# Edge-key construction folded into one 64-row matmul over four PSUM banks, with the GAT weight products and the h evacuation rescheduled

A Trainium2 kernel in raw Bass, reviewed for correctness before it was run.

## The reference

~~~python
import numpy as np
import jax
import jax.numpy as jnp
def _softmax(x, axis=-1):
    return jax.nn.softmax(x, axis=axis)
def _gelu(x):
    return jax.nn.gelu(x, approximate=True)
def _silu(x):
    return jax.nn.silu(x)
def _sigmoid(x):
    return jax.nn.sigmoid(x)
def _layernorm(x, axis=-1, eps=1e-05):
    m = jnp.mean(x, axis=axis, keepdims=True)
    v = jnp.var(x, axis=axis, keepdims=True)
    return (x - m) / jnp.sqrt(v + eps)
def _scatter_add(tgt, idx, src, axis=0):
    return tgt.at[idx].add(src)
def _segment_sum(src, seg, n):
    return jax.ops.segment_sum(src, seg, n)
kernel_name = 'mk_gnn_resnorm_d2_gnn_r32_5c9825'
def setup_inputs(seed: int=0):
    np.random.seed(seed)
    _w = jnp.asarray
    def _rec_inputs():
        import jax
        import jax.numpy as jnp
        _gk = jax.random.key(seed)
        x = -0.0005963 + 1.001 * jax.random.normal(jax.random.fold_in(_gk, 1), (96, 1024), jnp.float32)
        _s = jax.random.randint(jax.random.fold_in(_gk, 2), (1536,), 0, 96, jnp.int32)
        _d = jax.random.randint(jax.random.fold_in(_gk, 3), (1536,), 0, 96, jnp.int32)
        _loop = jnp.arange(96, dtype=jnp.int32)
        src = jnp.concatenate([_s, _d, _loop])
        dst = jnp.concatenate([_d, _s, _loop])
        _o = jnp.argsort(dst, stable=True)
        src = src[_o]
        dst = dst[_o]
        edge_type_5 = jax.random.randint(jax.random.fold_in(_gk, 13), (3168,), 0, 5, jnp.int32)
        return (x, src, dst, edge_type_5)
    x, src, dst, edge_type_5 = _rec_inputs()
    def _L0_gnn_setup():
        import jax, jax.numpy as jnp
        import numpy as np
        N = 96
        E = 3072
        IN_F = 1024
        OUT_F = 1024
        H = 16
        D = OUT_F // H
        NUM_ETYPES = 4
        def _build_mask(edge_index, edge_type, edge_type_weights, dtype):
            src, dst = (edge_index[0], edge_index[1])
            w = jax.nn.softplus(edge_type_weights)
            mask = jnp.full((N, N), -jnp.inf, dtype=dtype)
            mask = mask.at[src, dst].set(w[edge_type - 1])
            diag = jnp.diagonal(mask)
            idx = jnp.arange(N)
            mask = mask.at[idx, idx].set(jnp.where(jnp.isneginf(diag), w[3], diag))
            return mask
        key = jax.random.key(seed)
        ks = jax.random.split(key, 20)
        p = lambda k, shape: jax.random.normal(k, shape, dtype=jnp.float32) * 0.02
        return {'x': jax.random.normal(ks[0], (N, IN_F), dtype=jnp.float32), 'edge_index': jax.random.randint(ks[1], (2, E), 0, N), 'edge_type': jax.random.randint(ks[2], (E,), 1, NUM_ETYPES + 1), 'edge_type_weights': jnp.ones((NUM_ETYPES,), jnp.float32) + 0.1 * jax.random.normal(ks[3], (NUM_ETYPES,), dtype=jnp.float32), 'wq': p(ks[4], (OUT_F, IN_F)), 'bq': p(ks[5], (OUT_F,)), 'wk': p(ks[6], (OUT_F, IN_F)), 'bk': p(ks[7], (OUT_F,)), 'wv': p(ks[8], (OUT_F, IN_F)), 'bv': p(ks[9], (OUT_F,)), 'wiq': p(ks[10], (OUT_F, OUT_F)), 'biq': p(ks[11], (OUT_F,)), 'wik': p(ks[12], (OUT_F, OUT_F)), 'bik': p(ks[13], (OUT_F,)), 'wiv': p(ks[14], (OUT_F, OUT_F)), 'biv': p(ks[15], (OUT_F,)), 'wo': p(ks[16], (OUT_F, OUT_F)), 'bo': p(ks[17], (OUT_F,))}
    _L0_gnn_all = _L0_gnn_setup()
    _L0_gnn_in = {k: v for k, v in _L0_gnn_all.items() if k in ('edge_type_weights', 'wq', 'bq', 'wk', 'bk', 'wv', 'bv', 'wiq', 'biq', 'wik', 'bik', 'wiv', 'biv', 'wo', 'bo')}
    del _L0_gnn_all
    def _L1_gnn_setup():
        import jax, jax.numpy as jnp
        import numpy as np
        NEG_SLOPE = 0.1
        EPS = 1e-05
        key = jax.random.key(seed)
        k1, k2, k3, k4, k5 = jax.random.split(key, 5)
        N, E, DIN, DOUT = (10000, 5000, 1024, 1024)
        x = jax.random.normal(k1, (N, DIN), dtype=jnp.float32)
        W = jax.random.normal(k2, (DIN, DOUT), dtype=jnp.float32) * 0.02
        a = jax.random.normal(k3, (1, 2 * DOUT), dtype=jnp.float32) * 0.02
        src = jax.random.randint(k4, (E,), 0, N, dtype=jnp.int64)
        dst = jax.random.randint(k5, (E,), 0, N, dtype=jnp.int64)
        return {'x': x, 'W': W, 'a': a, 'src': src, 'dst': dst}
    _L1_gnn_all = _L1_gnn_setup()
    _L1_gnn_in = {k: v for k, v in _L1_gnn_all.items() if k in ('W', 'a')}
    del _L1_gnn_all
    return {'x': x, 'src': src, 'dst': dst, 'edge_type_5': edge_type_5, 'L0_gnn_edge_type_weights': _L0_gnn_in['edge_type_weights'], 'L0_gnn_wq': _L0_gnn_in['wq'], 'L0_gnn_bq': _L0_gnn_in['bq'], 'L0_gnn_wk': _L0_gnn_in['wk'], 'L0_gnn_bk': _L0_gnn_in['bk'], 'L0_gnn_wv': _L0_gnn_in['wv'], 'L0_gnn_bv': _L0_gnn_in['bv'], 'L0_gnn_wiq': _L0_gnn_in['wiq'], 'L0_gnn_biq': _L0_gnn_in['biq'], 'L0_gnn_wik': _L0_gnn_in['wik'], 'L0_gnn_bik': _L0_gnn_in['bik'], 'L0_gnn_wiv': _L0_gnn_in['wiv'], 'L0_gnn_biv': _L0_gnn_in['biv'], 'L0_gnn_wo': _L0_gnn_in['wo'], 'L0_gnn_bo': _L0_gnn_in['bo'], 'L1_gnn_W': _L1_gnn_in['W'], 'L1_gnn_a': _L1_gnn_in['a']}
def reference(x, src, dst, edge_type_5, L0_gnn_edge_type_weights, L0_gnn_wq, L0_gnn_bq, L0_gnn_wk, L0_gnn_bk, L0_gnn_wv, L0_gnn_bv, L0_gnn_wiq, L0_gnn_biq, L0_gnn_wik, L0_gnn_bik, L0_gnn_wiv, L0_gnn_biv, L0_gnn_wo, L0_gnn_bo, L1_gnn_W, L1_gnn_a):
    import jax
    import jax.numpy as jnp
    def _L0_gnn_ref(x, edge_index, edge_type, edge_type_weights, wq, bq, wk, bk, wv, bv, wiq, biq, wik, bik, wiv, biv, wo, bo):
        import jax, jax.numpy as jnp
        import numpy as np
        N = 96
        E = 3072
        IN_F = 1024
        OUT_F = 1024
        H = 16
        D = OUT_F // H
        NUM_ETYPES = 4
        def _build_mask(edge_index, edge_type, edge_type_weights, dtype):
            src, dst = (edge_index[0], edge_index[1])
            w = jax.nn.softplus(edge_type_weights)
            mask = jnp.full((N, N), -jnp.inf, dtype=dtype)
            mask = mask.at[src, dst].set(w[edge_type - 1])
            diag = jnp.diagonal(mask)
            idx = jnp.arange(N)
            mask = mask.at[idx, idx].set(jnp.where(jnp.isneginf(diag), w[3], diag))
            return mask
        q = x @ wq.T + bq
        k = x @ wk.T + bk
        v = x @ wv.T + bv
        q2 = (q @ wiq.T + biq).reshape(N, H, D).transpose(1, 0, 2)
        k2 = (k @ wik.T + bik).reshape(N, H, D).transpose(1, 0, 2)
        v2 = (v @ wiv.T + biv).reshape(N, H, D).transpose(1, 0, 2)
        mask = _build_mask(edge_index, edge_type, edge_type_weights, x.dtype)
        scale = 1.0 / np.sqrt(D).astype(np.float32)
        scores = jnp.einsum('hnd,hmd->hnm', q2, k2) * scale + mask[None]
        attn = jax.nn.softmax(scores, axis=-1)
        out = jnp.einsum('hnm,hmd->hnd', attn, v2)
        out = out.transpose(1, 0, 2).reshape(N, OUT_F)
        return out @ wo.T + bo
    def _L1_gnn_ref(x, W, a, src, dst):
        import jax, jax.numpy as jnp
        import numpy as np
        NEG_SLOPE = 0.1
        EPS = 1e-05
        N = x.shape[0]
        d = W.shape[1]
        h = x @ W
        a_l, a_r = (a[0, :d], a[0, d:])
        al = h @ a_l
        ar = h @ a_r
        e = jnp.exp(-jax.nn.leaky_relu(al[src] + ar[dst], negative_slope=NEG_SLOPE))
        rowsum = jax.ops.segment_sum(e, src, num_segments=N)
        h_prime = jax.ops.segment_sum(e[:, None] * h[dst], src, num_segments=N)
        h_prime = h_prime / (rowsum[:, None] + EPS)
        return jax.nn.elu(h_prime)
    edge_index = jnp.stack([src, dst])
    x = _layernorm(x + _L0_gnn_ref(x, edge_index, edge_type_5, L0_gnn_edge_type_weights, L0_gnn_wq, L0_gnn_bq, L0_gnn_wk, L0_gnn_bk, L0_gnn_wv, L0_gnn_bv, L0_gnn_wiq, L0_gnn_biq, L0_gnn_wik, L0_gnn_bik, L0_gnn_wiv, L0_gnn_biv, L0_gnn_wo, L0_gnn_bo), axis=-1)
    x = _layernorm(x + _L1_gnn_ref(x, L1_gnn_W, L1_gnn_a, src, dst), axis=-1)
    return x
_drawn_inputs = setup_inputs
def setup_inputs(seed=0):
    import zlib
    import numpy as np
    out = dict(_drawn_inputs(seed))
    spreads = {}
    factors = {'L0_gnn_edge_type_weights': 42.054,
     'L0_gnn_wq': 6.761,
     'L0_gnn_bq': 8.0,
     'L0_gnn_wk': 6.74,
     'L0_gnn_bk': 64.0,
     'L0_gnn_bv': 6.031,
     'L0_gnn_wiq': 6.834,
     'L0_gnn_biq': 21.342,
     'L0_gnn_wik': 6.785,
     'L0_gnn_bik': 64.0,
     'L0_gnn_biv': 3.845}
    for name, (base, spread) in spreads.items():
        noise = np.random.default_rng([zlib.crc32(name.encode()), seed]).standard_normal(out[name].shape)
        drawn = base * np.exp(spread * noise) if base else spread * noise
        out[name] = jnp.asarray(drawn.astype(out[name].dtype))
    for name, factor in factors.items():
        out[name] = (out[name] * factor).astype(out[name].dtype)
    return out
~~~

## The kernel before

This version passed the check below.

Parts that the change does not touch are left out, as marked.

~~~python
import concourse.bass as bass
from concourse import mybir
from contextlib import ExitStack
def build(nc, x, src, dst, edge_type_5, etw, wq, bq, wk, bk, wv, bv, wiq, biq, wik, bik, wiv, biv, wo, bo,
          gat_w, gat_a, out):
    f32, bf16, i32 = mybir.dt.float32, mybir.dt.bfloat16, mybir.dt.int32
    ALU, ACT, AX = mybir.AluOpType, mybir.ActivationFunctionType, mybir.AxisListType
    N, F = x.shape
    P = 128
    KC = F // P
    HEADS, HD = 16, F // 16
    HALF = F // 2
    SCALE = HD ** -0.5
    EC = 32
    EP = src.shape[0] // EC
    EG = 4
    WARM_UP = (8, 4)
    NEG = -1.0e30
    EPS = 1e-5
    TR = 256
    TPM = F // TR
    NRAW, NWT = 6, 6
    STREAM = [wq, wk, wiq, wik, wv, wiv, wo]
    TILES = TPM * len(STREAM)
    T_WQ, T_WK, T_WIQ, T_WIK, T_WV, T_WIV, T_WO = [TPM * m for m in range(7)]
    BANDED_OUT = (T_WQ, T_WK, T_WV, T_WO)
    GAT_W_AFTER = (T_WIV + 1, T_WIV + 3, T_WO + 1, T_WO + 3)
    HALVED_LOADS = 1
# ... lines 29 to 31 left out
    with ctx:
        def sb(name, shape, dt=f32):
            return ctx.enter_context(nc.sbuf_tensor(name, shape, dt))
        def ps(name):
            return ctx.enter_context(nc.psum_tensor(name, [P, 512], f32))
        def sem(name):
            return ctx.enter_context(nc.semaphore(name))
# ... lines 39 to 54 left out
        wsum = sb("wsum", [P, F])
        wa = sb("wa", [P, 2, KC])
        wa_sum = sb("wa_sum", [P, 2])
        wa_prod = sb("wa_prod", [P, F])
        ones = sb("ones", [P, N])
        mean_rows = sb("mean_rows", [P, N])
        logit_parts = sb("logit_parts", [N, 4])
        ident = sb("ident", [P, P])
        NB = 7
        bias_rows = sb("bias_rows", [NB * KC, P])
        biasT = sb("biasT", [P, NB * KC])
        small = sb("small", [P, 256])
        edge_rows_i = sb("edge_rows_i", [EC, 3, EP], i32)
        edge_rows = sb("edge_rows", [EC, 3, EP])
        edge_rows_b = sb("edge_rows_b", [EC, 2, EP], bf16)
        edge_cols = sb("edge_cols", [EP, 3, EC])
        edge_work = sb("edge_work", [EP, 5, EC])
        times_n = sb("times_n", [EC, EP], bf16)
        times_1 = sb("times_1", [EC, EP], bf16)
        later = sb("later", [EP, EP])
        node_ids = sb("node_ids", [EP, N])
        chunk_base = sb("chunk_base", [EP, EC])
        diag3 = sb("diag3", [N, N])
        latest_g = sb("latest_g", [N, EC // EG, N])
        latest = sb("latest", [N, N])
        latest_i = sb("latest_i", [N, N], i32)
        mask = sb("mask", [N, N])
        mask_part = sb("mask_part", [N, N])
        countT = sb("countT", [N, N])
        absentT = sb("absentT", [N, N])
        etw_all = sb("etw_all", [N, 4])
        etw_a = sb("etw_a", [N, 4])
        etw_soft = sb("etw_soft", [N, 4])
        gz = sb("gz", [N, 5, N])
        region = gat_w_sb[:, :, :].rearrange("p k n -> p (k n)").bitcast(bf16)
        key_src = region[0:EC, 0:EC * EP]
        key_dst = region[0:EC, EC * EP:2 * EC * EP]
        at = 2 * EC * EP
        src_hot = region[0:EP, at:at + EC * N].rearrange("p (c n) -> p c n", c=EC)
        dst_hot = region[0:EP, at + EC * N:at + 2 * EC * N].rearrange("p (c n) -> p c n", c=EC)
        dst_val = region[0:EP, at + 2 * EC * N:at + 3 * EC * N].rearrange("p (c n) -> p c n", c=EC)
        x_band = scratch[0:N, :]
        junk = scratch
        oT = qT
        yT = vT
        x1 = x_nodes
        h = v2
        elu_e = mixed
        elu_r = gat_a_all[0:N, 0, :]
        y2 = probs[:, :, :].rearrange("p h n -> p (h n)")[:, 0:F]
# ... lines 105 to 111 left out
        x_in, bias_in, natural_in = sem("x_in"), sem("bias_in"), sem("natural_in")
        edge_in, etw_in = sem("edge_in"), sem("etw_in")
        first_in = [[sem(f"first_in{tile}{j}") for j in range(2)] for tile in range(HALVED_LOADS)]
        gat_w_in = [sem(f"gat_w_in{g}") for g in range(4)]
# ... lines 116 to 145 left out
        STAT, AGG, VEPS, RSTD, NEGM, MHALF = 0, 24, 26, 27, 28, 29
        ROWSUM, ROWINV, NMAX, DOTS, AL, INV = 32, 48, 64, 80, 84, 86
        def col(c, w=1, p=N):
            return small[0:p, c:c + w]
        PIECES = (slice(0, HALF), slice(HALF, HALF + TR), slice(HALF + TR, F))
# ... lines 151 to 156 left out
        HEADS_OF = [[hh for hh in range(HEADS) if bank_of(hh) == b] for b in range(4)]
        HEAD_ORDER = [hh for b in range(4) for hh in HEADS_OF[b]]
# ... lines 159 to 162 left out
        def _(sp):
# ... lines 164 to 188 left out
            def load_gat_w(g):
                if g == 0:
                    sp.wait_ge(count_psum, 1)
                    sp.wait_ge(latest_psum, EC // EG)
                gw = gat_w.rearrange("(a k b) n -> a b k n", a=4, k=KC)
                for a in range(4):
# ... lines 195 to 209 left out
        def _(pool):
            links = [0]
            def link(ins):
                links[0] += 1
                ins.then_inc(pool_chain, 1)
                pool.wait_ge(pool_chain, links[0])
            link(nc.gpsimd.memset(ident[:, :], 0.0))
            nc.gpsimd.affine_select(out=ident[:, :], in_=ident[:, :], compare_op=ALU.not_equal, fill=1.0,
                                    base=0, pattern=[[-1, P]], channel_multiplier=1).then_inc(ident_ready, 1)
            for m, b in enumerate((bq, bk, bv, bo)):
                pool.dma_start(bias_rows[KC * m:KC * m + KC, :].rearrange("k (a d) -> k a d", a=4),
                               b.rearrange("(a k d) -> k a d", a=4, k=KC)).then_inc(bias_in, 16)
            for g in range(2):
                pool.dma_start(bias_rows[KC * 6 + 4 * g:KC * 6 + 4 * g + 4, :]
                               .rearrange("k (a d) -> k a d", a=4),
                               biv.rearrange("(g a k d) -> g k a d", g=2, a=4, k=4)[g]
                               ).then_inc(bias_in, 16)
            pool.dma_start(etw_all[:, :], etw.rearrange("(o n) -> o n", o=1).to_broadcast([N, 4])
                           ).then_inc(etw_in, 16)
            link(nc.gpsimd.memset(later[:, :], 1.0))
            link(nc.gpsimd.memset(diag3[:, :], 0.0))
            nc.gpsimd.memset(ones[:, :], 1.0)
            nc.gpsimd.memset(small[:, MHALF:MHALF + 1], -0.5)
            nc.gpsimd.memset(times_n[:, :], float(N))
            nc.gpsimd.memset(times_1[:, :], 1.0)
            nc.gpsimd.iota(node_ids[:, :], pattern=[[1, N]], base=0, channel_multiplier=0,
                           allow_small_or_imprecise_dtypes=True)
            nc.gpsimd.iota(chunk_base[:, :], pattern=[[4, EC]], base=3, channel_multiplier=0,
                           allow_small_or_imprecise_dtypes=True)
            nc.gpsimd.affine_select(out=later[:, :], in_=later[:, :], compare_op=ALU.is_gt, fill=0.0,
                                    base=0, pattern=[[1, EP]], channel_multiplier=-1)
            nc.gpsimd.affine_select(out=diag3[:, :], in_=diag3[:, :], compare_op=ALU.not_equal, fill=3.0,
                                    base=0, pattern=[[-1, N]], channel_multiplier=1).then_inc(pool_const, 1)
            pool.wait_ge(edge_in, 48)
            nc.gpsimd.tensor_copy(edge_rows[:, :, :], edge_rows_i[:, :, :]).then_inc(edge_conv, 1)
            link(nc.gpsimd.tensor_copy(edge_rows_b[:, :, :], edge_rows_i[:, 0:2, :]))
            for k, place in enumerate((key_src, key_dst)):
                nc.gpsimd.affine_select(out=place.rearrange("p (c e) -> p c e", c=EC),
                                        in_=edge_rows_b[:, k:k + 1, :].to_broadcast([EC, EC, EP]),
                                        compare_op=ALU.is_equal, fill=0.0, base=0,
                                        pattern=[[1, EC], [0, EP]], channel_multiplier=-1
                                        ).then_inc(keys_placed, 1)
            pool.wait_ge(edge_cols_ready, 1)
            pool.wait_ge(pool_const, 1)
            for k, hot in enumerate((src_hot, dst_hot)):
                link(nc.gpsimd.tensor_tensor(hot, node_ids[:, :].rearrange("p (c n) -> p c n", c=1)
                                        .to_broadcast([EP, EC, N]),
                                        edge_cols[:, k, :].rearrange("p (c n) -> p c n", n=1)
                                        .to_broadcast([EP, EC, N]), ALU.subtract))
                nc.gpsimd.tensor_scalar(hot, hot, 0.0, None, ALU.is_equal).then_inc(hot_ready, 1)
            pool.wait_ge(hot_ready, 2)
            pool.wait_ge(kept_ready, 1)
            nc.gpsimd.tensor_tensor(dst_val, dst_hot,
                                    edge_work[:, 4, :].rearrange("p (c n) -> p c n", n=1)
                                    .to_broadcast([EP, EC, N]), ALU.mult).then_inc(val_ready, 1)
            pool.dma_start(gat_a_all[:, :, :].rearrange("p a n -> p (a n)"), gat_a.to_broadcast([P, 2 * F])
                           ).then_inc(gat_a_in, 16)
            pool.wait_ge(gat_a_in, 16)
            for g in range(4):
                pool.wait_ge(gat_w_in[g], 64)
                for k in (2 * g, 2 * g + 1):
                    if k:
                        pool.wait_ge(wa1_ready, k)
                    nc.gpsimd.tensor_tensor(wa_prod[:, :], gat_w_sb[:, k, :], gat_a_all[:, 1, :], ALU.mult
                                            ).then_inc(wa_prod_ready, 1)
                    if k == 0:
# ... lines 276 to 282 left out
            for turn in range(2):
                pool.wait_ge(var_ready, turn + 1)
                nc.gpsimd.tensor_tensor(col(RSTD), col(VEPS), col(MHALF), ALU.pow).then_inc(rstd_ready, 1)
        @block.scalar
        def _(act):
            links = [0]
            def link(ins):
                links[0] += 1
                ins.then_inc(act_chain, 1)
                act.wait_ge(act_chain, links[0])
            nc.scalar.preload_act_table_set("natural_log_exp_and_others")
            for g in range(2):
                act.wait_ge(xT_psum, g + 1)
                nc.scalar.activation(xT[:, 4 * g:4 * g + 4, :], misc[g][:, 0:4 * N].rearrange(
                    "p (c n) -> p c n", c=4), ACT.Copy).then_inc(xT_ready, 1)
            for m, b in enumerate((biq, bik)):
                act.dma_start(bias_rows[KC * (4 + m):KC * (5 + m), :],
                              b.rearrange("(k p) -> k p", p=P)).then_inc(natural_in, 16)
            for k, e in enumerate((src, dst, edge_type_5)):
                act.dma_start(edge_rows_i[:, k, :], e.rearrange("(c e) -> c e", c=EC)).then_inc(edge_in, 16)
            act.wait_ge(bias_psum, 1)
            nc.scalar.activation(biasT[:, :], misc[2][:, 0:NB * KC], ACT.Copy).then_inc(bias_ready, 1)
            act.wait_ge(bias_ready, 1)
            dest = {T_WQ: (qT, 0), T_WK: (kT, 1), T_WIQ: (q2T, 4), T_WIK: (k2T, 5), T_WV: (vT, 2)}
            def evacuate(tile, turn):
                act.wait_ge(tile_done, tile + 1)
                m, t = matrix_of(tile), tile % TPM
                to, brow = dest[m]
                for j in range(2):
                    chunk = 4 * j + t if m in BANDED_OUT else 2 * t + j
                    last = nc.scalar.activation(to[:, chunk, :], acc[turn % 2][:, j * N:(j + 1) * N],
                                                ACT.Identity,
                                                bias=biasT[:, KC * brow + chunk:KC * brow + chunk + 1])
                last.then_inc(acc_read, 1)
            def exps(b):
                act.wait_ge(masked_ready, b + 1)
                for hh in HEADS_OF[b]:
                    nc.scalar.activation(probs[:, hh, :], probs[:, hh, :], ACT.Exp,
                                         bias=col(NMAX + 4 * b + slot_of(hh)),
                                         accum_out=col(ROWSUM + hh)).then_inc(probs_ready, 1)
            def add_up(k):
                act.wait_ge(wa_prod_ready, k + 1)
                nc.scalar.activation(wa_prod[:, :], wa_prod[:, :], ACT.Copy, accum_out=wa[:, 1, k:k + 1]
                                     ).then_inc(wa1_ready, 1)
            for tile in range(T_WIV):
                evacuate(tile, tile)
                if tile == TPM:
                    act.wait_ge(etw_pre, 1)
                    link(nc.scalar.activation(etw_a[:, :], etw_a[:, :], ACT.Exp))
                    nc.scalar.activation(etw_a[:, :], etw_a[:, :], ACT.Ln, bias=1.0).then_inc(etw_ln, 1)
# ... lines 333 to 338 left out
            for b in range(4):
                act.wait_ge(probsT_psum, b + 1)
                nc.scalar.activation(probsT[:, 4 * b:4 * b + 4, :], quarter(misc[b], N), ACT.Copy
                                     ).then_inc(probsT_ready, 1)
            add_up(2)
            for half in range(2):
                act.wait_ge(tile_done, T_WIV + 2 * half + 2)
                nc.scalar.activation(v2[:, half * HALF:(half + 1) * HALF], wide[half][0:N, :], ACT.Copy
                                     ).then_inc(wide_read, 1)
                add_up(3 + half)
            for k in range(5, KC):
                add_up(k)
            act.wait_ge(mean_psum, 1)
            nc.scalar.activation(mean_rows[:, :], misc[1][:, 0:N], ACT.Copy).then_inc(mean_rows_ready, 1)
            act.wait_ge(rstd_ready, 1)
            def evacuate_h(piece):
                act.wait_ge(h_psum, piece + 1)
                cols = PIECES[piece]
                nc.scalar.activation(h[:, cols], h_banks[piece][0:N, 0:width(piece)], ACT.Copy, scale=col(RSTD)
                                     ).then_inc(h_ready, 1)
            def elu_parts(piece):
                act.wait_ge(agg_psum, piece + 1)
                cols = PIECES[piece]
                nc.scalar.activation(elu_e[:, cols], z_banks[piece][0:N, 0:width(piece)], ACT.Exp, scale=col(INV)
                                     ).then_inc(elu_done, 1)
                nc.scalar.activation(elu_r[:, cols], z_banks[piece][0:N, 0:width(piece)], ACT.Relu, scale=col(INV)
                                     ).then_inc(elu_done, 1)
            act.wait_ge(gexp_in, 1)
            nc.scalar.activation(gz[:, 2, :], gz[:, 1, :], ACT.Exp).then_inc(gexp_out, 1)
            evacuate_h(0)
            act.wait_ge(inv_ready, 1)
            elu_parts(0)
            evacuate_h(1)
            elu_parts(1)
            evacuate_h(2)
            elu_parts(2)
        @block.vector
        def _(dve):
            links = [0]
            def link(ins):
                links[0] += 1
                ins.then_inc(dve_chain, 1)
                dve.wait_ge(dve_chain, links[0])
            arrived = [0] * NRAW
            def transpose_tile(tile):
# ... lines 384 to 394 left out
                        o = wt[:, to, :].rearrange("p (k j A b) -> p j A k b", k=KC, j=2, b=32)[:, j]
                    else:
                        i = raw[:, slot, :].rearrange("p (j c i) -> p j c i", j=2, i=256)[:, j]
                        o = wt[:, to, :].rearrange("p (k j c b) -> p j c k b", k=KC, j=2, b=32)[:, j]
                    nc.vector.transpose(o, i).then_inc(wt_ready, 1)
            def compare_keys(g):
                dve.wait_ge(keys_psum, g + 1)
                if g:
                    dve.wait_ge(keys_compared, g)
                for j in range(EG):
                    c = EG * g + j
                    last = nc.vector.scalar_tensor_tensor(
                        out=junk[0:EP, j * EP:(j + 1) * EP], in0=misc[g % 2][0:EP, j * EP:(j + 1) * EP],
                        scalar=edge_work[:, 0, c:c + 1], in1=later[:, :], op0=ALU.is_equal, op1=ALU.mult,
                        accum_out=edge_work[:, 1, c:c + 1])
                last.then_inc(keys_compared, 1)
            def read_latest(g):
                dve.wait_ge(latest_psum, g + 1)
                nc.vector.tensor_reduce(latest_g[:, g, :], misc[g % 4][0:N, 0:EG * N].rearrange(
                    "p (c n) -> p n c", c=EG), AX.X, ALU.max).then_inc(latest_read, 1)
            def build_mask():
                dve.wait_ge(latest_read, EC // EG)
                link(nc.vector.tensor_reduce(latest[:, :], latest_g[:, :, :].rearrange("p g n -> p n g"),
                                             AX.X, ALU.max))
                link(nc.vector.tensor_tensor(latest[:, :], latest[:, :], diag3[:, :], ALU.max))
# ... lines 420 to 423 left out
                nc.vector.scalar_tensor_tensor(out=etw_soft[:, :], in0=etw_all[:, :], scalar=0.0,
                                               in1=etw_a[:, :], op0=ALU.max, op1=ALU.add)
                link(nc.vector.tensor_scalar(mask[:, :], latest[:, :], 2.5, NEG, ALU.is_lt, ALU.mult))
                for w in range(4):
                    link(nc.vector.tensor_scalar(gz[:, 0, :], mask_part[:, :], float(w),
# ... lines 429 to 445 left out
            def statistics(parts):
# ... lines 447 to 451 left out
                link(nc.vector.bn_aggr(col(AGG, 2), small[0:N, STAT:STAT + 6 * count]))
                nc.vector.tensor_scalar(col(VEPS), col(AGG + 1), EPS, None, ALU.add).then_inc(var_ready, 1)
            dve.wait_ge(x_in, 16)
            nc.vector.tensor_copy(x_band[:, :].rearrange("p (k a d) -> p a k d", k=KC, a=4),
                                  x_nodes[:, :].rearrange("p (a k d) -> p a k d", k=KC, a=4)
                                  ).then_inc(x_band_ready, 1)
            transpose_tile(0)
            def products_with_a(ks):
                for k in ks:
                    dve.wait_ge(gat_w_in[k // 2], 64)
                    if k:
                        dve.wait_ge(wa_ready, k)
                    nc.vector.scalar_tensor_tensor(
                        out=junk[:, :], in0=gat_w_sb[:, k, :], scalar=1.0, in1=gat_a_all[:, 0, :],
                        op0=ALU.mult, op1=ALU.mult, accum_out=wa[:, 0, k:k + 1]).then_inc(wa_ready, 1)
            def divide_mix(g):
                dve.wait_ge(mix_psum, g + 1)
# ... lines 469 to 471 left out
                for e in range(2):
                    nc.vector.tensor_tensor(to[:, e], heads[:, e], inv[:, e].to_broadcast([N, 4, 2, 32]),
                                            ALU.mult).then_inc(mixed_ready, 1)
            def evacuate_oT(g):
                dve.wait_ge(oT_psum, g + 1)
                nc.vector.tensor_tensor(
                    oT[:, 4 * g:4 * g + 4, :], misc[g][:, 0:4 * N].rearrange("p (c n) -> p c n", c=4),
                    biasT[:, 6 * KC + 4 * g:6 * KC + 4 * g + 4].rearrange("p (c n) -> p c n", n=1)
                    .to_broadcast([P, 4, N]), ALU.add).then_inc(oT_ready, 1)
            def residual_1(b):
                dve.wait_ge(tile_done, T_WO + 2 * b + 2)
                for i in range(4):
                    chunk = 4 * (i % 2) + 2 * b + i // 2
                    nc.vector.scalar_tensor_tensor(
                        out=yT[:, chunk, :], in0=misc[2 + b][:, i * N:(i + 1) * N],
                        scalar=biasT[:, 3 * KC + chunk:3 * KC + chunk + 1], in1=xT[:, chunk, :],
                        op0=ALU.add, op1=ALU.add).then_inc(yT_ready, 1)
            def edge_columns():
                dve.wait_ge(etw_in, 16)
                nc.vector.scalar_tensor_tensor(out=etw_a[:, :], in0=etw_all[:, :], scalar=-1.0,
                                               in1=etw_all[:, :], op0=ALU.mult, op1=ALU.min).then_inc(etw_pre, 1)
                dve.wait_ge(edge_psum, 1)
                nc.vector.tensor_copy(edge_cols[:, :, :], misc[3][0:EP, 0:3 * EC].rearrange(
                    "p (k c) -> p k c", k=3)).then_inc(edge_cols_ready, 1)
                dve.wait_ge(edge_cols_ready, 1)
                dve.wait_ge(pool_const, 1)
                nc.vector.scalar_tensor_tensor(out=edge_work[:, 0, :], in0=edge_cols[:, 0, :], scalar=float(N),
                                               in1=edge_cols[:, 1, :], op0=ALU.mult, op1=ALU.add)
                link(nc.vector.tensor_scalar(edge_work[:, 2, :], edge_cols[:, 2, :], 0.0, 4.0, ALU.is_equal,
                                             ALU.mult))
                link(nc.vector.tensor_tensor(edge_work[:, 2, :], edge_work[:, 2, :], edge_cols[:, 2, :], ALU.add))
                link(nc.vector.tensor_tensor(edge_work[:, 3, :], edge_work[:, 2, :], chunk_base[:, :], ALU.add))
            for tile in range(1, TILES):
                transpose_tile(tile)
                if tile == T_WO + 1:
                    dve.wait_ge(probs_ready, HEADS)
                    link(nc.vector.reciprocal(col(ROWINV, HEADS), col(ROWSUM, HEADS)))
                    divide_mix(0)
                    evacuate_oT(0)
                if tile == 2:
                    edge_columns()
                    dve.wait_ge(xT_ready, 2)
                if 5 <= tile < 9:
                    compare_keys(2 * (tile - 5))
                    compare_keys(2 * (tile - 5) + 1)
                if tile == 8:
                    dve.wait_ge(keys_compared, EC // EG)
                    nc.vector.scalar_tensor_tensor(out=edge_work[:, 4, :], in0=edge_work[:, 1, :],
                                                   scalar=0.5, in1=edge_work[:, 3, :], op0=ALU.is_lt,
                                                   op1=ALU.mult).then_inc(kept_ready, 1)
                if 15 <= tile < 19:
                    read_latest(2 * (tile - 15))
                    read_latest(2 * (tile - 15) + 1)
                if tile == 18:
                    dve.wait_ge(count_psum, 1)
                    nc.vector.tensor_copy(countT[:, :], wide[0][0:N, 0:N]).then_inc(count_ready, 1)
                    dve.wait_ge(count_ready, 1)
                    nc.vector.tensor_scalar(absentT[:, :], countT[:, :], 0.5, NEG, ALU.is_lt, ALU.mult)
                    build_mask()
                    dve.wait_ge(mask_ready, 1)
                if tile == T_WIV:
                    for b in range(4):
                        mask_scores(b)
            dve.wait_ge(gat_a_in, 16)
            products_with_a((0, 1))
            divide_mix(1)
            products_with_a((2,))
            evacuate_oT(1)
            products_with_a((3, 4, 5, 6, 7))
            residual_1(0)
            residual_1(1)
            dve.wait_ge(wa_ready, KC)
            dve.wait_ge(wa1_ready, KC)
            nc.vector.tensor_reduce(wa_sum[:, :], wa[:, :, :], AX.X, ALU.add).then_inc(wa_sum_ready, 1)
            dve.wait_ge(y_psum, 2)
            statistics(wide[half][0:N, :] for half in range(2))
            nc.vector.tensor_scalar(col(NEGM), col(AGG), -1.0, None, ALU.mult).then_inc(neg_mean_ready, 1)
            dve.wait_ge(dots_psum, 1)
            link(nc.vector.tensor_copy(logit_parts[:, :], misc[0][0:N, 0:4]))
            dve.wait_ge(neg_mean_ready, 1)
            link(nc.vector.scalar_tensor_tensor(out=col(DOTS, 2), in0=logit_parts[:, 2:4], scalar=col(NEGM),
                                                in1=logit_parts[:, 0:2], op0=ALU.mult, op1=ALU.add))
            dve.wait_ge(rstd_ready, 1)
            nc.vector.tensor_scalar(col(AL, 2), col(DOTS, 2), col(RSTD), None, ALU.mult
                                    ).then_inc(logits_ready, 1)
            dve.wait_ge(logits_ready, 1)
            dve.wait_ge(spread_psum, 1)
            link(nc.vector.tensor_scalar(gz[:, 0, :], misc[2][0:N, 0:N], col(AL + 1), None, ALU.add))
            link(nc.vector.scalar_tensor_tensor(out=gz[:, 3, :], in0=gz[:, 0, :], scalar=0.1,
                                                in1=gz[:, 0, :], op0=ALU.mult, op1=ALU.max))
            nc.vector.scalar_tensor_tensor(out=gz[:, 1, :], in0=gz[:, 3, :], scalar=-1.0, in1=absentT[:, :],
                                           op0=ALU.mult, op1=ALU.add).then_inc(gexp_in, 1)
            for half in range(2):
                nc.vector.tensor_scalar(
                    x1[:, :].rearrange("p (a k d) -> p k a d", a=4, k=KC)[:, 4 * half:4 * half + 4],
                    wide[half][0:N, :].rearrange("p (k a d) -> p k a d", k=4, a=4),
                    col(AGG), col(RSTD), ALU.subtract, ALU.mult).then_inc(x1_ready, 1)
            dve.wait_ge(gexp_out, 1)
            nc.vector.tensor_tensor(gz[:, 4, :], gz[:, 2, :], countT[:, :], ALU.mult).then_inc(adj_ready, 1)
            dve.wait_ge(degree_psum, 1)
            link(nc.vector.tensor_scalar(col(INV + 1), misc[1][0:N, 0:1], EPS, None, ALU.add))
# ... lines 573 to 586 left out
            for half in range(2):
                span = slice(half * HALF, (half + 1) * HALF)
                nc.vector.tensor_scalar(final[:, span], y2[:, span], col(AGG), col(RSTD), ALU.subtract,
                                        ALU.mult).then_inc(final_ready, 1)
        @block.tensor
        def _(pe):
            pe.wait_ge(ident_ready, 1)
            for _ in range(WARM_UP[0]):
                nc.tensor.matmul(misc[3][:, 0:P], ident[:, :], ident[:, :], start=True, stop=True)
            pe.wait_ge(x_band_ready, 1)
            for k in range(KC):
                last = nc.tensor.transpose(misc[k // 4][:, (k % 4) * N:(k % 4 + 1) * N], x_band[:, k * P:(k + 1) * P],
                                           ident[0:N, 0:N])
                if k % 4 == 3:
                    last.then_inc(xT_psum, 1)
            for _ in range(WARM_UP[1]):
                nc.tensor.matmul(misc[3][:, 0:P], ident[:, :], ident[:, :], start=True, stop=True)
            def transpose_biases():
                pe.wait_ge(bias_in, 16 * 6)
                pe.wait_ge(natural_in, 16 * 2)
                nc.tensor.transpose(misc[2][:, 0:NB * KC], bias_rows[:, :], ident[0:NB * KC, 0:NB * KC]
                                    ).then_inc(bias_psum, 1)
            def transpose_edges():
                pe.wait_ge(edge_conv, 1)
                for k in range(3):
                    last = nc.tensor.transpose(misc[3][0:EP, k * EC:(k + 1) * EC], edge_rows[:, k, :],
                                               ident[0:EC, 0:EC])
                last.then_inc(edge_psum, 1)
            def column_products(tile, rhs):
                turn = tile
                m, slot = matrix_of(tile), tile % NWT
                if turn >= 2:
                    pe.wait_ge(acc_read, turn - 1)
                for j in range(2):
                    pe.wait_ge(wt_ready, 2 * tile + j + 1)
                    for k in range(KC):
                        last = nc.tensor.matmul(acc[turn % 2][:, j * N:(j + 1) * N],
                                                wt[:, slot, k * TR + j * P:k * TR + (j + 1) * P],
                                                rhs[:, k, :], start=(k == 0), stop=(k == KC - 1))
                last.then_inc(tile_done, 1)
            def row_products(tile, part):
                slot, t = tile % NWT, tile % TPM
                pe.wait_ge(wt_ready, 2 * tile + 2)
                order = (0, 4, 1, 5, 2, 6, 3, 7)
                for i in range(4 * part, 4 * part + 4):
                    k = order[i]
                    if tile == T_WIV and i % 2 == 0:
                        pe.wait_ge(acc_read, T_WV + i // 2 + 1)
                    last = nc.tensor.matmul(wide[t // 2][0:N, (t % 2) * TR:(t % 2 + 1) * TR],
                                            vT[:, k, :], wt[:, slot, k * TR:(k + 1) * TR],
                                            start=(i == 0), stop=(i == KC - 1))
                if part == 1:
                    last.then_inc(tile_done, 1)
            def spread_keys(g):
                if g >= 2:
                    pe.wait_ge(keys_compared, g - 1)
                span = slice(g * EG * EP, (g + 1) * EG * EP)
                nc.tensor.matmul(misc[g % 2][0:EP, 0:EG * EP], times_n[:, :], key_src[:, span],
                                 start=True, stop=False)
                nc.tensor.matmul(misc[g % 2][0:EP, 0:EG * EP], times_1[:, :], key_dst[:, span],
                                 start=False, stop=True).then_inc(keys_psum, 1)
            def latest_edges(g):
                if g >= 4:
                    pe.wait_ge(latest_read, g - 3)
                for j in range(EG):
                    last = nc.tensor.matmul(misc[g % 4][0:N, j * N:(j + 1) * N], src_hot[:, EG * g + j, :],
                                            dst_val[:, EG * g + j, :], start=True, stop=True)
                last.then_inc(latest_psum, 1)
            sources = {T_WQ: xT, T_WK: xT, T_WIQ: qT, T_WIK: kT, T_WV: xT}
            pe.wait_ge(xT_ready, 2)
            for tile in range(T_WIV):
                if tile == T_WIQ:
                    pe.wait_ge(acc_read, T_WK)
                if tile == T_WIK:
                    pe.wait_ge(acc_read, T_WIQ)
                column_products(tile, sources[matrix_of(tile)])
                if tile == 0:
                    transpose_biases()
                if tile == 1:
                    transpose_edges()
                if tile == 3:
                    pe.wait_ge(keys_placed, 2)
                    pe.wait_ge(pool_const, 1)
                if 3 <= tile < 7:
                    spread_keys(2 * (tile - 3))
                    spread_keys(2 * (tile - 3) + 1)
                if tile == 12:
                    pe.wait_ge(val_ready, 1)
                    pe.wait_ge(hot_ready, 2)
                    pe.wait_ge(keys_compared, EC // EG)
                if 12 <= tile < 16:
                    latest_edges(2 * (tile - 12))
                    latest_edges(2 * (tile - 12) + 1)
                if tile == 13:
                    for c in range(EC):
                        last = nc.tensor.matmul(wide[0][0:N, 0:N], dst_hot[:, c, :], src_hot[:, c, :],
                                                start=(c == 0), stop=(c == EC - 1))
                    last.then_inc(count_psum, 1)
                if tile == T_WV + 1:
                    pe.wait_ge(acc_read, T_WV)
                    pe.wait_ge(latest_read, EC // EG)
                    for b in range(4):
                        for hh in HEADS_OF[b]:
# ... lines 690 to 749 left out
            for t in range(TPM):
                project(t, 1, (0, 1))
            def graph_products(piece, ks, start=False):
                for k in ks:
                    nc.tensor.matmul(h_banks[piece][0:N, 0:width(piece)], yT[:, k, :],
                                     gat_w_sb[:, k, PIECES[piece]], start=(start and k == ks[0]), stop=False)
            def subtract_mean(piece):
                nc.tensor.matmul(h_banks[piece][0:N, 0:width(piece)], mean_rows[:, :], wsum[:, PIECES[piece]],
                                 start=False, stop=True).then_inc(h_psum, 1)
            for g in range(4):
                pe.wait_ge(gat_w_in[g], 64)
# ... lines 761 to 776 left out
            nc.tensor.matmul(misc[1][:, 0:N], col(NEGM).to_broadcast([N, P]), ident[0:N, 0:N],
                             start=True, stop=True).then_inc(mean_psum, 1)
            graph_products(1, (0, 1, 2, 3), start=True)
            pe.wait_ge(logits_ready, 1)
            nc.tensor.matmul(misc[2][0:N, 0:N], col(AL).to_broadcast([N, N]), ident[0:N, 0:N],
                             start=True, stop=True).then_inc(spread_psum, 1)
            pe.wait_ge(mean_rows_ready, 1)
            pe.wait_ge(wsum_ready, 1)
# ... lines 785 to 788 left out
            def aggregate(piece):
                pe.wait_ge(h_ready, piece + 1)
                nc.tensor.matmul(z_banks[piece][0:N, 0:width(piece)], gz[:, 4, :], h[:, PIECES[piece]],
                                 start=True, stop=True).then_inc(agg_psum, 1)
            pe.wait_ge(adj_ready, 1)
            nc.tensor.matmul(misc[1][0:N, 0:1], gz[:, 4, :], ones[0:N, 0:1], start=True, stop=True
# ... lines 795 to 802 left out
_INS = ['x', 'src', 'dst', 'edge_type_5', 'L0_gnn_edge_type_weights', 'L0_gnn_wq', 'L0_gnn_bq', 'L0_gnn_wk',
        'L0_gnn_bk', 'L0_gnn_wv', 'L0_gnn_bv', 'L0_gnn_wiq', 'L0_gnn_biq', 'L0_gnn_wik', 'L0_gnn_bik',
        'L0_gnn_wiv', 'L0_gnn_biv', 'L0_gnn_wo', 'L0_gnn_bo', 'L1_gnn_W', 'L1_gnn_a']
def kernel(**inputs):
# ... lines 807 to 812 left out
    for name in _INS:
        a = _np.ascontiguousarray(inputs[name])
        arrays[f"in_{name}"] = a
        args.append(nc.dram_tensor(f"in_{name}", a.shape, _mybir.dt.from_np(a.dtype), kind="ExternalInput").ap())
    out = nc.dram_tensor("out_0", (96, 1024), _mybir.dt.float32, kind="ExternalOutput").ap()
# ... lines 818 to 821 left out
~~~

## The change

The pair key 96·src + dst is now built by a single K=64 matmul per group. Source ids sit on partitions 0–31 and destination ids on 32–63, spread over the chunks by one multiply with a doubled identity, instead of two selects and two accumulating matmuls. Key groups rotate through four PSUM banks, so TensorE can run further ahead of the comparisons. The first product with `a` moves into the last weight stream, and ScalarE evacuates the second piece of h before it waits for the row-sum inverse.

~~~diff
--- before.py
+++ after.py
@@ -63,15 +63,14 @@
         NB = 7
         bias_rows = sb("bias_rows", [NB * KC, P])
         biasT = sb("biasT", [P, NB * KC])
         small = sb("small", [P, 256])
-        edge_rows_i = sb("edge_rows_i", [EC, 3, EP], i32)
-        edge_rows = sb("edge_rows", [EC, 3, EP])
-        edge_rows_b = sb("edge_rows_b", [EC, 2, EP], bf16)
+        edge_rows_i = sb("edge_rows_i", [2 * EC, 3, EP], i32)
+        edge_rows = sb("edge_rows", [2 * EC, 3, EP])
         edge_cols = sb("edge_cols", [EP, 3, EC])
         edge_work = sb("edge_work", [EP, 5, EC])
-        times_n = sb("times_n", [EC, EP], bf16)
-        times_1 = sb("times_1", [EC, EP], bf16)
+        key_weights = sb("key_weights", [2 * EC, EP], bf16)
+        own_chunk = sb("own_chunk", [2 * EC, EC])
         later = sb("later", [EP, EP])
         node_ids = sb("node_ids", [EP, N])
         chunk_base = sb("chunk_base", [EP, EC])
         diag3 = sb("diag3", [N, N])
@@ -86,11 +85,10 @@
         etw_a = sb("etw_a", [N, 4])
         etw_soft = sb("etw_soft", [N, 4])
         gz = sb("gz", [N, 5, N])
         region = gat_w_sb[:, :, :].rearrange("p k n -> p (k n)").bitcast(bf16)
-        key_src = region[0:EC, 0:EC * EP]
-        key_dst = region[0:EC, EC * EP:2 * EC * EP]
-        at = 2 * EC * EP
+        key_rows = region[0:2 * EC, 0:EC * EP]
+        at = EC * EP
         src_hot = region[0:EP, at:at + EC * N].rearrange("p (c n) -> p c n", c=EC)
         dst_hot = region[0:EP, at + EC * N:at + 2 * EC * N].rearrange("p (c n) -> p c n", c=EC)
         dst_val = region[0:EP, at + 2 * EC * N:at + 3 * EC * N].rearrange("p (c n) -> p c n", c=EC)
         x_band = scratch[0:N, :]
@@ -229,29 +227,29 @@
             link(nc.gpsimd.memset(later[:, :], 1.0))
             link(nc.gpsimd.memset(diag3[:, :], 0.0))
             nc.gpsimd.memset(ones[:, :], 1.0)
             nc.gpsimd.memset(small[:, MHALF:MHALF + 1], -0.5)
-            nc.gpsimd.memset(times_n[:, :], float(N))
-            nc.gpsimd.memset(times_1[:, :], 1.0)
+            nc.gpsimd.memset(key_weights[0:EC, :], float(N))
+            nc.gpsimd.memset(key_weights[EC:2 * EC, :], 1.0)
+            nc.gpsimd.tensor_tensor(own_chunk[:, :], ident[0:2 * EC, 0:EC], ident[0:2 * EC, EC:2 * EC], ALU.add)
             nc.gpsimd.iota(node_ids[:, :], pattern=[[1, N]], base=0, channel_multiplier=0,
                            allow_small_or_imprecise_dtypes=True)
             nc.gpsimd.iota(chunk_base[:, :], pattern=[[4, EC]], base=3, channel_multiplier=0,
                            allow_small_or_imprecise_dtypes=True)
             nc.gpsimd.affine_select(out=later[:, :], in_=later[:, :], compare_op=ALU.is_gt, fill=0.0,
                                     base=0, pattern=[[1, EP]], channel_multiplier=-1)
             nc.gpsimd.affine_select(out=diag3[:, :], in_=diag3[:, :], compare_op=ALU.not_equal, fill=3.0,
                                     base=0, pattern=[[-1, N]], channel_multiplier=1).then_inc(pool_const, 1)
-            pool.wait_ge(edge_in, 48)
-            nc.gpsimd.tensor_copy(edge_rows[:, :, :], edge_rows_i[:, :, :]).then_inc(edge_conv, 1)
-            link(nc.gpsimd.tensor_copy(edge_rows_b[:, :, :], edge_rows_i[:, 0:2, :]))
-            for k, place in enumerate((key_src, key_dst)):
-                nc.gpsimd.affine_select(out=place.rearrange("p (c e) -> p c e", c=EC),
-                                        in_=edge_rows_b[:, k:k + 1, :].to_broadcast([EC, EC, EP]),
-                                        compare_op=ALU.is_equal, fill=0.0, base=0,
-                                        pattern=[[1, EC], [0, EP]], channel_multiplier=-1
-                                        ).then_inc(keys_placed, 1)
+            pool.wait_ge(edge_in, 64)
+            nc.gpsimd.tensor_copy(edge_rows[0:EC, 1:3, :], edge_rows_i[0:EC, 1:3, :])
+            nc.gpsimd.tensor_copy(edge_rows[:, 0, :], edge_rows_i[:, 0, :]).then_inc(edge_conv, 1)
+            pool.wait_ge(edge_conv, 1)
+            pool.wait_ge(pool_const, 1)
+            nc.gpsimd.tensor_tensor(key_rows.rearrange("p (c e) -> p c e", c=EC),
+                                    edge_rows[:, 0:1, :].to_broadcast([2 * EC, EC, EP]),
+                                    own_chunk[:, :].rearrange("p (c e) -> p c e", e=1)
+                                    .to_broadcast([2 * EC, EC, EP]), ALU.mult).then_inc(keys_placed, 1)
             pool.wait_ge(edge_cols_ready, 1)
-            pool.wait_ge(pool_const, 1)
             for k, hot in enumerate((src_hot, dst_hot)):
                 link(nc.gpsimd.tensor_tensor(hot, node_ids[:, :].rearrange("p (c n) -> p c n", c=1)
                                         .to_broadcast([EP, EC, N]),
                                         edge_cols[:, k, :].rearrange("p (c n) -> p c n", n=1)
@@ -298,9 +296,10 @@
             for m, b in enumerate((biq, bik)):
                 act.dma_start(bias_rows[KC * (4 + m):KC * (5 + m), :],
                               b.rearrange("(k p) -> k p", p=P)).then_inc(natural_in, 16)
             for k, e in enumerate((src, dst, edge_type_5)):
-                act.dma_start(edge_rows_i[:, k, :], e.rearrange("(c e) -> c e", c=EC)).then_inc(edge_in, 16)
+                act.dma_start(edge_rows_i[0:EC, k, :], e.rearrange("(c e) -> c e", c=EC)).then_inc(edge_in, 16)
+            act.dma_start(edge_rows_i[EC:2 * EC, 0, :], dst.rearrange("(c e) -> c e", c=EC)).then_inc(edge_in, 16)
             act.wait_ge(bias_psum, 1)
             nc.scalar.activation(biasT[:, :], misc[2][:, 0:NB * KC], ACT.Copy).then_inc(bias_ready, 1)
             act.wait_ge(bias_ready, 1)
             dest = {T_WQ: (qT, 0), T_WK: (kT, 1), T_WIQ: (q2T, 4), T_WIK: (k2T, 5), T_WV: (vT, 2)}
@@ -365,11 +364,11 @@
                                      ).then_inc(elu_done, 1)
             act.wait_ge(gexp_in, 1)
             nc.scalar.activation(gz[:, 2, :], gz[:, 1, :], ACT.Exp).then_inc(gexp_out, 1)
             evacuate_h(0)
+            evacuate_h(1)
             act.wait_ge(inv_ready, 1)
             elu_parts(0)
-            evacuate_h(1)
             elu_parts(1)
             evacuate_h(2)
             elu_parts(2)
         @block.vector
@@ -403,9 +402,9 @@
                     dve.wait_ge(keys_compared, g)
                 for j in range(EG):
                     c = EG * g + j
                     last = nc.vector.scalar_tensor_tensor(
-                        out=junk[0:EP, j * EP:(j + 1) * EP], in0=misc[g % 2][0:EP, j * EP:(j + 1) * EP],
+                        out=junk[0:EP, j * EP:(j + 1) * EP], in0=misc[g % 4][0:EP, j * EP:(j + 1) * EP],
                         scalar=edge_work[:, 0, c:c + 1], in1=later[:, :], op0=ALU.is_equal, op1=ALU.mult,
                         accum_out=edge_work[:, 1, c:c + 1])
                 last.then_inc(keys_compared, 1)
             def read_latest(g):
@@ -505,8 +504,10 @@
                 transpose_tile(tile)
                 if tile == T_WO + 1:
                     dve.wait_ge(probs_ready, HEADS)
                     link(nc.vector.reciprocal(col(ROWINV, HEADS), col(ROWSUM, HEADS)))
+                    dve.wait_ge(gat_a_in, 16)
+                    products_with_a((0,))
                     divide_mix(0)
                     evacuate_oT(0)
                 if tile == 2:
                     edge_columns()
@@ -531,14 +532,13 @@
                     dve.wait_ge(mask_ready, 1)
                 if tile == T_WIV:
                     for b in range(4):
                         mask_scores(b)
-            dve.wait_ge(gat_a_in, 16)
-            products_with_a((0, 1))
+            products_with_a((1, 2))
             divide_mix(1)
-            products_with_a((2,))
+            products_with_a((3,))
             evacuate_oT(1)
-            products_with_a((3, 4, 5, 6, 7))
+            products_with_a((4, 5, 6, 7))
             residual_1(0)
             residual_1(1)
             dve.wait_ge(wa_ready, KC)
             dve.wait_ge(wa1_ready, KC)
@@ -608,9 +608,9 @@
                                     ).then_inc(bias_psum, 1)
             def transpose_edges():
                 pe.wait_ge(edge_conv, 1)
                 for k in range(3):
-                    last = nc.tensor.transpose(misc[3][0:EP, k * EC:(k + 1) * EC], edge_rows[:, k, :],
+                    last = nc.tensor.transpose(misc[3][0:EP, k * EC:(k + 1) * EC], edge_rows[0:EC, k, :],
                                                ident[0:EC, 0:EC])
                 last.then_inc(edge_psum, 1)
             def column_products(tile, rhs):
                 turn = tile
@@ -637,15 +637,13 @@
                                             start=(i == 0), stop=(i == KC - 1))
                 if part == 1:
                     last.then_inc(tile_done, 1)
             def spread_keys(g):
-                if g >= 2:
-                    pe.wait_ge(keys_compared, g - 1)
-                span = slice(g * EG * EP, (g + 1) * EG * EP)
-                nc.tensor.matmul(misc[g % 2][0:EP, 0:EG * EP], times_n[:, :], key_src[:, span],
-                                 start=True, stop=False)
-                nc.tensor.matmul(misc[g % 2][0:EP, 0:EG * EP], times_1[:, :], key_dst[:, span],
-                                 start=False, stop=True).then_inc(keys_psum, 1)
+                if g >= 4:
+                    pe.wait_ge(keys_compared, g - 3)
+                nc.tensor.matmul(misc[g % 4][0:EP, 0:EG * EP], key_weights[:, :],
+                                 key_rows[:, g * EG * EP:(g + 1) * EG * EP],
+                                 start=True, stop=True).then_inc(keys_psum, 1)
             def latest_edges(g):
                 if g >= 4:
                     pe.wait_ge(latest_read, g - 3)
                 for j in range(EG):
@@ -664,10 +662,11 @@
                     transpose_biases()
                 if tile == 1:
                     transpose_edges()
                 if tile == 3:
-                    pe.wait_ge(keys_placed, 2)
-                    pe.wait_ge(pool_const, 1)
+                    pe.wait_ge(keys_placed, 1)
+                    pe.wait_ge(edge_cols_ready, 1)
+                    pe.wait_ge(bias_ready, 1)
                 if 3 <= tile < 7:
                     spread_keys(2 * (tile - 3))
                     spread_keys(2 * (tile - 3) + 1)
                 if tile == 12:
~~~

## The check

The check is the build for the chip, then a run in the instruction-level simulator with its race detector on. The run must end, and the outputs must be finite and agree with the reference within bounds. The ways it can end:

A. it passes
B. a data race: two accesses to the same memory (SBUF, PSUM or DRAM) that nothing orders, a PSUM bank conflict among them
C. a semaphore race: a wait that different increments can meet, or an increment or clear that is not ordered with a wait and can change what the wait sees
D. deadlock or hang: instructions wait on each other for ever, whether the build finds the cycle, the simulator stops, or the run times out
E. NaN or inf turns up in an output or on the way
F. wrong values: finite, but they differ from the reference by more than the check allows
G. a read of memory that was never written or still holds another tile's data, or an access out of bounds
H. the build refuses the kernel: no space, an operand or instruction that the hardware rules do not allow, or a check of the builder such as low-precision accumulation
I. the chip stops the program with an error

## The review, before the run

**Key layout.** `own_chunk` is `ident[0:64, 0:32] + ident[0:64, 32:64]`, so row p is 1 at c = p or c = p − 32. `key_rows` therefore holds src on rows 0–31 and dst on rows 32–63, at their own chunk and zero elsewhere. Weights of 96 and 1 give 96·src + dst ≤ 9215. Ids up to 95 are exact in bf16 and the sum is exact in fp32.

**Unwritten memory.** Planes 1 and 2 of `edge_rows` are never filled on partitions 32–63. The readers are `edge_rows[:, 0:1, :]` and `edge_rows[0:EC, k, :]`, and neither touches them. The multiply writes all of `key_rows`.

**Edge input.** Four DMAs each add 16, and `pool.wait_ge(edge_in, 64)` is the full total.

**Pool ordering.**
- `ident` is written before two linked memsets, whose waits precede the `own_chunk` add.
- `own_chunk` and both `key_weights` memsets precede the `pool_const` increment. Pool waits for it before the multiply.
- `edge_rows` is covered by `pool.wait_ge(edge_conv, 1)`.
- The old code already let a later Pool completion cover earlier ones: the `MHALF` memset has no semaphore of its own.
- TensorE dropped its `pool_const` wait, but `keys_placed` is raised after Pool has passed that wait. `key_weights` and `ones` stay ordered.

**Aliased region.** Keys occupy 0–3167 and the three hot arrays end at 3168 + 9216 = 12384, inside 16384. `load_gat_w(0)` still waits for `count_psum` and all eight `latest_psum`. Together they follow every TensorE read of the region.

**PSUM banks.** The keys now also use `misc[2]` and `misc[3]`.
- `misc[2]` held the biases, and `bias_ready` is waited for.
- `misc[3]` held the edge columns, and `edge_cols_ready` is waited for.
- `misc[0]` and `misc[1]` are covered by `xT_ready` 2.
- Group g ≥ 4 waits for `keys_compared` ≥ g − 3, so group g − 4 has been read. Both sides use `g % 4`.
- 396 columns fit the 512 of a bank. `start=True, stop=True` leaves no accumulation group open; the Trainium skill's page "PSUM — Partial Sum Buffer" says the start flag clears the bank's written bits before overwriting.
- `latest_edges` still waits for all eight comparisons.

**Progress of the key loop.** TensorE at tile 5 needs `keys_compared` 1 and 2. VectorE supplies them at its tile 5 from groups made at TensorE tile 3. Tile 6 needs 3 and 4, supplied at VectorE tile 6. Weight transposes precede the comparisons in each trip, so no cycle forms.

**Early product with `a`.** `products_with_a((0,))` runs after `transpose_tile(25)`. `GAT_W_AFTER` puts weight group 0 after tile 21, ahead of tile 25 in the load order, so its four DMAs are already issued. `gat_a_in` depends on VectorE through `edge_cols_ready` at tile 2 and `kept_ready` at tile 8. `junk` was last written by the comparisons, which were waited for at tile 8. Later products wait for `wa_ready`, and indices 0–7 each appear once.

**Least trusted: the ScalarE reorder.** `evacuate_h(1)` now precedes `inv_ready` and `elu_parts(0)`. Reaching `inv_ready` needs `gexp_out`, which is issued earlier, and TensorE's degree matmul. A hang would require TensorE to wait on `elu_done` before `subtract_mean(1)`, and the visible code has no such wait.

`h_ready` 2 no longer implies that `elu_parts(0)` has read `z_banks[0]`. A race would arise if `z_banks[1]` shared that bank. The bank tuples are not shown, but at `adj_ready` `misc[0]`, `misc[2]` and both `wide` banks have had their earlier contents read, so distinct z banks are available. `h_banks[1]` cannot be `z_banks[0]`, because the old order ran `aggregate(0)` before evacuating h(1). `RSTD` is not rewritten until the second statistics.

Chances: A 85%, B 6%, C 1%, D 3%, E 1%, F 2%, G 1%, H 1%, I 0%.

Forecast: A

## The result

The version failed with a data race.

~~~text
RaceCondition: Serialization hazard (Pool instruction with Q7 core 2 writing SBUF partitions 32-47 then Pool instruction with Q7 core 0 writing SBUF partitions 32-47): the earlier instruction is Pool instruction #18 and engine Pool is only synchronized with Pool instructions through #16 when the current instruction issues; two Q7 cores both reading, or both writing, the same 16 SBUF partitions at the same time can corrupt data and hang the Pool engine (seen on trn2 hardware). Make the Pool engine wait for the earlier instruction's completion before it issues the current one.
Earlier instruction:
I-249 :  PL Memset out=[dt.float32@small_set+29:[[256, 128], [1, 1]]] mode=Const constant=3204448256 
Current instruction:
I-251 :  PL Memset out=[dt.bfloat16@key_weights_set+3168:[[99, 32], [1, 99]]] mode=Const constant=16256 
~~~

## The repair

A later version passed the same check. Against the failing version:

~~~diff
--- before.py
+++ after.py
@@ -222,20 +222,20 @@
                                .rearrange("k (a d) -> k a d", a=4),
                                biv.rearrange("(g a k d) -> g k a d", g=2, a=4, k=4)[g]
                                ).then_inc(bias_in, 16)
             pool.dma_start(etw_all[:, :], etw.rearrange("(o n) -> o n", o=1).to_broadcast([N, 4])
                            ).then_inc(etw_in, 16)
             link(nc.gpsimd.memset(later[:, :], 1.0))
             link(nc.gpsimd.memset(diag3[:, :], 0.0))
             nc.gpsimd.memset(ones[:, :], 1.0)
             nc.gpsimd.memset(small[:, MHALF:MHALF + 1], -0.5)
+            link(nc.gpsimd.memset(key_weights[:, :], 1.0))
             nc.gpsimd.memset(key_weights[0:EC, :], float(N))
-            nc.gpsimd.memset(key_weights[EC:2 * EC, :], 1.0)
             nc.gpsimd.tensor_tensor(own_chunk[:, :], ident[0:2 * EC, 0:EC], ident[0:2 * EC, EC:2 * EC], ALU.add)
             nc.gpsimd.iota(node_ids[:, :], pattern=[[1, N]], base=0, channel_multiplier=0,
                            allow_small_or_imprecise_dtypes=True)
             nc.gpsimd.iota(chunk_base[:, :], pattern=[[4, EC]], base=3, channel_multiplier=0,
                            allow_small_or_imprecise_dtypes=True)
             nc.gpsimd.affine_select(out=later[:, :], in_=later[:, :], compare_op=ALU.is_gt, fill=0.0,
                                     base=0, pattern=[[1, EP]], channel_multiplier=-1)
             nc.gpsimd.affine_select(out=diag3[:, :], in_=diag3[:, :], compare_op=ALU.not_equal, fill=3.0,
                                     base=0, pattern=[[-1, N]], channel_multiplier=1).then_inc(pool_const, 1)
~~~

## Why

**The fault.** The cause is the new line `nc.gpsimd.memset(key_weights[EC:2 * EC, :], 1.0)`. `EC` is 32, so this Pool instruction starts at partition 32 and covers 32–63. The access pattern in the message agrees: offset 3168 = 32 · 99, then 32 rows of 99 elements. Constant 16256 is 0x3F80, which is 1.0 in bf16.

The earlier instruction in the message is `nc.gpsimd.memset(small[:, MHALF:MHALF + 1], -0.5)`. Its constant 3204448256 is 0xBF000000, which is −0.5, and it covers 128 partitions from partition 0.

**How the message comes about.** The message gives partitions 32–47 of the `small` memset to Q7 core 2, and partitions 32–47 of the `key_weights` memset to core 0. That fits a model in which an instruction's share is counted from its own start partition: the first 16 partitions go to core 0, wherever they lie. The Trainium skill's page "GPSIMD Engine Reference" says that consecutive Pool instructions are no barrier between the cores, and that a core starts the next instruction once its own share is done.

The order in the code is as follows.
1. `link(nc.gpsimd.memset(diag3[:, :], 0.0))` makes Pool wait. Counting back from #18 over the `ones` memset (#17), this fits the message's "synchronized … through #16".
2. The `ones` and `small` memsets follow with no wait. Core 2 writes partitions 32–47 in both.
3. `key_weights[0:EC, :]` follows with no wait, on partitions 0–31.
4. `key_weights[EC:2 * EC, :]` issues. Core 0 may write partitions 32–47 while core 2 is still busy there with the `small` memset.

The two memsets touch different tensors and no common byte. The hazard is two cores writing the same block of 16 partitions. The old `times_n` and `times_1` were separate tensors that both started at partition 0, like the other memsets of that run, so by this model each block met the same core there.

By the same model the line is exposed on its other side too. The next instruction writes `own_chunk[:, :]` on partitions 0–63, with core 2 on 32–47, and nothing makes it wait for the memset. The report names only the earlier pair.

**The repair.** It deletes the memset that starts at partition 32. It writes `link(nc.gpsimd.memset(key_weights[:, :], 1.0))` over all 64 rows, then overwrites rows 0–31 with `float(N)`. Both start at partition 0, so the cores keep their usual blocks and neither neighbour conflicts. The final contents are the same: 96 on rows 0–31 and 1 on rows 32–63. By the same model this removes the overlap itself, so it is a cure and not a silenced check.

The `link` orders the full write before the partial overwrite. Whether the check needs it is not settled, because the same core would make both writes to each block. Keeping the offset memset with waits on both sides might also work; not run.

The repair changes nothing else. The four-bank key rotation, the early product with `a` and the ScalarE reorder stand unchanged in the version that passed.

**Not settled.** The start-relative share is read from one message. Why the report names the `small` memset rather than the `ones` memset is not shown.

## On a chip

The tool message says that two Q7 cores writing the same 16 partitions at once can corrupt data and hang the Pool engine, and that this was seen on trn2 hardware, so the fault is not only the checker's. The Trainium skill's page "GPSIMD Engine Reference" supports the missing order between cores, but its measured case is a stale read, not this pair of writes. No run on a chip is shown for this kernel.

## The review in hindsight

The review put 85% on a pass and 6% on a race. The race it described was one among the `z_banks`, which the passing version keeps as they were.

The gap is under Pool ordering: "`own_chunk` and both `key_weights` memsets precede the `pool_const` increment", backed by "The old code already let a later Pool completion cover earlier ones". Both statements hold, and the passing version still relies on `pool_const` in the same way, but they address only whether later readers were covered. The review did not ask whether Pool instructions writing different tensors need order among themselves.

The old unlinked run of memsets is no precedent for that question. `times_n[:, :]` and `times_1[:, :]` both started at partition 0, while `key_weights[EC:2 * EC, :]` starts at 32. It stands between full-height or 64-row Pool writes (`small`, `own_chunk`) with no `link` on either side. Comparing start partitions along that unlinked run would have singled out this line. The exact share of each core comes from the tool message, but an unordered Pool write at a new start partition was visible before any run.

The key layout, region sizes and `misc` bank counts were worked through soundly, and the later pass agrees with them.

## What to carry to other kernels

When a change splits a GpSimd fill into partition ranges, list the start partition of every Pool instruction between two waits for Pool's own completions; a wait for a DMA or another engine need not order them. One that starts away from partition 0 can put a different Q7 core on a block of 16 partitions that a neighbouring instruction is still writing, even when the two tensors share no bytes. Filling the whole height from partition 0, waiting for that fill, and then overwriting the lower rows, also from partition 0, avoided the hazard here. A semaphore on a later Pool instruction that protects readers says nothing about order between the cores before it.
